# A change to a kernel

A Trainium2 kernel in Tile. Each change is traced through the code before it is run; then its result is given, and at the end why.

## The inputs

From the reference program:

~~~python
kernel_name = 'mk_flamingo_gated_d2_seqx_r8_1e4a97'
~~~

The reference program's inputs, by name, type and shape:

~~~text
x: float32 [16, 256, 128]
ctx_1024: float32 [16, 64, 128]
mask_BxS2_if1: int32 [16, 64]
mask_BxS2_ik0: int32 [16, 64]
g_xattn: float32 [2]
g_ffn: float32 [2]
L0_xattn_Wq: float32 [128, 128]
L0_xattn_Wk: float32 [128, 128]
L0_xattn_Wv: float32 [128, 128]
L0_xattn_Wo: float32 [128, 128]
L0_ffn_wqkv: float32 [2, 128, 1536]
L0_ffn_q_scale: float32 [2, 64]
L0_ffn_k_scale: float32 [2, 64]
L0_ffn_wo: float32 [2, 512, 128]
L0_ffn_ln_g: float32 [2, 128]
L0_ffn_ln_b: float32 [2, 128]
L0_ffn_w1: float32 [2, 128, 682]
L0_ffn_b1: float32 [2, 682]
L0_ffn_w2: float32 [2, 341, 128]
L0_ffn_b2: float32 [2, 128]
L1_xattn_Wq: float32 [128, 128]
L1_xattn_bq: float32 [128]
L1_xattn_Wk: float32 [128, 128]
L1_xattn_bk: float32 [128]
L1_xattn_Wv: float32 [128, 128]
L1_xattn_bv: float32 [128]
L1_xattn_Wfc: float32 [128, 128]
L1_xattn_bfc: float32 [128]
L1_ffn_router_w: float32 [8, 128]
L1_ffn_w1: float32 [128, 1536]
L1_ffn_w2: float32 [1536, 128]
~~~

## The kernel

This version passes the check below.

~~~python
from contextlib import ExitStack, contextmanager
import numpy as np
import concourse.bass as bass
import concourse.tile as tile
from concourse import mybir
from concourse.masks import make_identity
from concourse._compat import with_exitstack
F32 = mybir.dt.float32
BF16 = mybir.dt.bfloat16
I32 = mybir.dt.int32
U32 = mybir.dt.uint32
AF = mybir.ActivationFunctionType
ALU = mybir.AluOpType
AX = mybir.AxisListType
P = 128
B, S, D = 16, 256, 128
NT = B * S // P
SK = 64
XH, XD = 16, 8
LH, LD, W = 8, 64, 64
INNER = LH * LD
DEPTH = 2
HID = 341
HCH = [(0, 128), (128, 128), (256, 85)]
E = 8
MW = 1536
MCH = MW // P
FILL = -1.0e30
LN_EPS = 1e-5
def interleave(tasks, width):
    tasks, active, done = list(tasks), [], set()
    while tasks or active:
        while tasks and len(active) < width and done.issuperset(tasks[0][1]):
            key, _, gen = tasks.pop(0)
            active.append((key, gen))
        for item in list(active):
            try:
                next(item[1])
            except StopIteration:
                done.add(item[0])
                active.remove(item)
@with_exitstack
def flamingo_kernel(ctx: ExitStack, tc: tile.TileContext, a: dict, out: bass.AP):
    nc = tc.nc
    def pool(name, bufs, **kw):
        return ctx.enter_context(tc.tile_pool(name=name, bufs=bufs, **kw))
    const = pool("const", 1)
    wts = pool("wts", 1)
    resid = pool("resid", 1)
    small = pool("small", 4)
    ps_pools = {}
    @contextmanager
    def psum(tag, n_big, n_bank):
        with ExitStack() as st:
            for kind, n in (("big", n_big), ("bank", n_bank)):
                if n:
                    ps_pools[kind] = st.enter_context(
                        tc.tile_pool(name=f"{kind}_{tag}", bufs=n, space=bass.MemoryType.PSUM)
                    )
            yield
    def big(name):
        return ps_pools["big"].tile([P, 1024], F32, tag="big", name=name)
    def bank(name):
        return ps_pools["bank"].tile([P, 512], F32, tag="bank", name=name)
    prep_scope = ExitStack()
    prep = prep_scope.enter_context(tc.tile_pool(name="prep", bufs=1))
    prep_scope.enter_context(psum("prep", 0, 4))
    x_sb = resid.tile([P, NT, D], F32, tag="x", name="x_sb")
    x_in = a["x"].rearrange("b (t p) d -> p (b t) d", p=P)
    ctx_nat = prep.tile([P, B * SK // P, D], F32, tag="ctx_nat", name="ctx_nat")
    nc.scalar.dma_start(
        ctx_nat, a["ctx_1024"].rearrange("b k d -> (b k) d").rearrange("(t p) d -> p t d", p=P)
    )
    for q in range(4):
        nc.sync.dma_start(x_sb[:, 8 * q : 8 * q + 8, :], x_in[:, 8 * q : 8 * q + 8, :])
    NATS = [
        "L0_xattn_Wq", "L0_xattn_Wk", "L0_xattn_Wv", "L0_xattn_Wo",
        "L1_xattn_Wq", "L1_xattn_Wk", "L1_xattn_Wv", "L1_xattn_Wfc",
    ]
    w_nat = prep.tile([P, len(NATS), D], F32, tag="w_nat", name="w_nat")
    for i, n in enumerate(NATS):
        nc.scalar.dma_start(w_nat[:, i, :], a[n])
    rw_nat = prep.tile([E, D], F32, tag="rw_nat", name="rw_nat")
    nc.scalar.dma_start(rw_nat, a["L1_ffn_router_w"])
    g_raw = prep.tile([P, 4], F32, tag="g_raw", name="g_raw")
    nc.sync.dma_start(g_raw[:, 0:2], a["g_xattn"].unsqueeze(0).partition_broadcast(P))
    nc.sync.dma_start(g_raw[:, 2:4], a["g_ffn"].unsqueeze(0).partition_broadcast(P))
    mask_i = prep.tile([P, 2, B * SK], I32, tag="mask_i", name="mask_i")
    for i, n in enumerate(("mask_BxS2_if1", "mask_BxS2_ik0")):
        nc.sync.dma_start(
            mask_i[:, i, :],
            a[n].rearrange("b k -> (b k)").unsqueeze(0).partition_broadcast(P),
        )
    fill_c = prep.tile([3, 2], F32, tag="fill_c", name="fill_c")
    nc.sync.dma_start(fill_c, a["fill_parts"])
    rows = prep.tile([20, P], F32, tag="rows", name="rows")
    nc.vector.memset(rows, 0.0)
    for l in range(DEPTH):
        for ag in range(2):
            r = 6 * l + 3 * ag
            b1 = a["L0_ffn_b1"][l, ag * HID : (ag + 1) * HID]
            nc.sync.dma_start(rows[r : r + 2, :], b1[0:256].rearrange("(c p) -> c p", p=P))
            nc.sync.dma_start(rows[r + 2 : r + 3, 0:85], b1[256:HID].unsqueeze(0))
    nc.sync.dma_start(rows[12:14, :], a["L0_ffn_ln_g"])
    nc.sync.dma_start(rows[14:16, :], a["L0_ffn_ln_b"])
    nc.sync.dma_start(rows[16:18, :], a["L0_ffn_b2"])
    nc.sync.dma_start(rows[18:19, :], a["L1_xattn_bq"].unsqueeze(0))
    nc.sync.dma_start(rows[19:20, :], a["L1_xattn_bk"].unsqueeze(0))
    brow = const.tile([1, 2, P], F32, tag="brow", name="brow")
    nc.sync.dma_start(brow[:, 0, :], a["L1_xattn_bv"].unsqueeze(0))
    nc.sync.dma_start(brow[:, 1, :], a["L1_xattn_bfc"].unsqueeze(0))
    wqkv = wts.tile([P, DEPTH, 3 * INNER], F32, tag="wqkv", name="wqkv")
    wo = wts.tile([P, DEPTH, 4, D], F32, tag="wo", name="wo")
    w1 = wts.tile([P, DEPTH, 2 * HID], F32, tag="w1", name="w1")
    w2 = wts.tile([P, DEPTH, 3, D], F32, tag="w2", name="w2")
    for l in range(DEPTH):
        nc.sync.dma_start(wqkv[:, l, :], a["L0_ffn_wqkv"][l])
        nc.sync.dma_start(wo[:, l], a["L0_ffn_wo"][l].rearrange("(c p) d -> p c d", p=P))
        nc.sync.dma_start(w1[:, l, :], a["L0_ffn_w1"][l])
        nc.sync.dma_start(
            w2[:, l, 0:2, :], a["L0_ffn_w2"][l, 0:256].rearrange("(c p) d -> p c d", p=P)
        )
        nc.sync.dma_start(w2[0:85, l, 2, :], a["L0_ffn_w2"][l, 256:HID])
    rope = wts.tile([P, 2, 2, 2, LD], F32, tag="rope", name="rope")
    nc.sync.dma_start(
        rope.rearrange("p t c q d -> p t (c q d)"),
        a["rope"].rearrange("(t p) c q d -> p t (c q d)", p=P),
    )
    qk_scale = wts.tile([P, DEPTH, 2, LD], F32, tag="qk_scale", name="qk_scale")
    for i, n in enumerate(("L0_ffn_q_scale", "L0_ffn_k_scale")):
        for l in range(DEPTH):
            nc.sync.dma_start(qk_scale[:, l, i, :], a[n][l].unsqueeze(0).partition_broadcast(P))
    mw1 = wts.tile([P, MW], F32, tag="mw1", name="mw1")
    nc.sync.dma_start(mw1, a["L1_ffn_w1"])
    mw2 = wts.tile([P, MCH, D], F32, tag="mw2", name="mw2")
    nc.sync.dma_start(mw2, a["L1_ffn_w2"].rearrange("(c p) d -> p c d", p=P))
    ident = const.tile([P, P], F32, tag="ident", name="ident")
    make_identity(nc, ident)
    ident_bf = const.tile([P, P], BF16, tag="ident_bf", name="ident_bf")
    nc.vector.tensor_copy(ident_bf, ident)
    ones_bf = const.tile([3, P], BF16, tag="ones_bf", name="ones_bf")
    nc.vector.memset(ones_bf, 1.0)
    ones_row = const.tile([1, P], F32, tag="ones_row", name="ones_row")
    nc.vector.memset(ones_row, 1.0)
    neg_half = const.tile([P, 16], F32, tag="neg_half", name="neg_half")
    nc.gpsimd.memset(neg_half, -0.5)
    iota_e = const.tile([P, E], F32, tag="iota_e", name="iota_e")
    nc.gpsimd.iota(
        iota_e, pattern=[[1, E]], base=0, channel_multiplier=0,
        allow_small_or_imprecise_dtypes=True,
    )
    head_of = const.tile([P, XH], F32, tag="head_of", name="head_of")
    nc.gpsimd.memset(head_of, 1.0)
    nc.gpsimd.affine_select(
        out=head_of, in_=head_of, compare_op=ALU.is_ge, fill=0.0,
        base=0, pattern=[[-XD, XH]], channel_multiplier=1,
    )
    nc.gpsimd.affine_select(
        out=head_of, in_=head_of, compare_op=ALU.is_ge, fill=0.0,
        base=XD - 1, pattern=[[XD, XH]], channel_multiplier=-1,
    )
    causal = const.tile([P, SK], BF16, tag="causal", name="causal")
    nc.gpsimd.memset(causal, 0.0)
    nc.gpsimd.affine_select(
        out=causal, in_=causal, compare_op=ALU.is_ge, fill=FILL,
        base=0, pattern=[[-1, SK]], channel_multiplier=1,
    )
    lmask = const.tile([P, 2, P], BF16, tag="lmask", name="lmask")
    nc.gpsimd.memset(lmask, 0.0)
    for v in range(2):
        for wi in range(2):
            part = lmask[64 * wi : 64 * wi + 64, v, :]
            nc.gpsimd.affine_select(
                out=part, in_=part, compare_op=ALU.is_ge, fill=FILL,
                base=0, pattern=[[1, P]], channel_multiplier=-1,
            )
            nc.gpsimd.affine_select(
                out=part, in_=part, compare_op=ALU.is_ge, fill=FILL,
                base=W, pattern=[[-1, P]], channel_multiplier=1,
            )
    nc.gpsimd.memset(lmask[0:64, 0, 0:W], FILL)
    tg = const.tile([P, 4], F32, tag="tg", name="tg")
    nc.scalar.activation(tg, g_raw, AF.Tanh)
    mask_f = prep.tile([P, 2, B * SK], F32, tag="mask_f", name="mask_f")
    nc.vector.tensor_copy(mask_f, mask_i)
    pen = const.tile([3, 2, B * SK], BF16, tag="pen", name="pen")
    for i in range(2):
        nc.vector.tensor_scalar(
            pen[:, i, :], mask_f[0:3, i, :], 0.0, fill_c[:, i : i + 1], ALU.is_equal, ALU.mult
        )
    key_on = const.tile([P, B * SK], F32, tag="key_on", name="key_on")
    nc.vector.tensor_single_scalar(key_on, mask_f[:, 1, :], 0.0, op=ALU.not_equal)
    cols_ps = bank("cols_ps")
    nc.tensor.transpose(cols_ps[:, 0:20], rows, ident[0:20, 0:20])
    cols = const.tile([P, 20], F32, tag="cols", name="cols")
    nc.vector.tensor_copy(cols, cols_ps[:, 0:20])
    RSD = 1.0 / float(np.sqrt(np.float32(XD)))
    bq_s = const.tile([P, 1], F32, tag="bq_s", name="bq_s")
    nc.vector.tensor_scalar_mul(bq_s, cols[:, 18:19], RSD)
    wT = const.tile([P, len(NATS), D], F32, tag="wT", name="wT")
    for j in range(2):
        ps = bank(f"wT_ps{j}")
        for i in range(4):
            nc.tensor.transpose(ps[:, i * P : (i + 1) * P], w_nat[:, 4 * j + i, :], ident)
        nc.scalar.copy(wT[:, 4 * j : 4 * j + 4, :], ps.rearrange("p (i o) -> p i o", i=4))
    rw_ps = bank("rw_ps")
    nc.tensor.transpose(rw_ps[:, 0:E], rw_nat, ident[0:E, 0:E])
    rwT = const.tile([P, E], F32, tag="rwT", name="rwT")
    nc.vector.tensor_copy(rwT, rw_ps[:, 0:E])
    ctxT = const.tile([P, B, 2, SK], F32, tag="ctxT", name="ctxT")
    for j in range(2):
        ps = bank(f"ctxT_ps{j}")
        for i in range(4):
            nc.tensor.transpose(ps[:, i * P : (i + 1) * P], ctx_nat[:, 4 * j + i, :], ident)
        src = ps.rearrange("p (b k) -> p b k", k=SK)
        nc.scalar.copy(ctxT[:, 8 * j : 8 * j + 8, 0, :], src)
        nc.vector.tensor_copy(ctxT[:, 8 * j : 8 * j + 8, 1, :], src)
    prep_scope.close()
    def norm(src, dst, name):
        st = small.tile([P, 2, 6], F32, tag="st", name=f"st_{name}")
        mv = small.tile([P, 2, 2], F32, tag="mv", name=f"mv_{name}")
        for t in range(2):
            nc.vector.bn_stats(st[:, t, :], src[:, t, :])
            nc.vector.bn_aggr(mv[:, t, :], st[:, t, :])
        ve = small.tile([P, 2], F32, tag="ve", name=f"ve_{name}")
        nc.vector.tensor_scalar_add(ve, mv[:, :, 1], LN_EPS)
        rstd = small.tile([P, 2], F32, tag="rstd", name=f"rstd_{name}")
        nc.gpsimd.tensor_tensor(rstd, ve, neg_half[:, 0:2], ALU.pow)
        for t in range(2):
            nc.vector.tensor_scalar(
                dst[:, t, :], src[:, t, :], mv[:, t, 0:1], rstd[:, t : t + 1],
                ALU.subtract, ALU.mult,
            )
    def turn(dst_ps, src):
        for t in range(2):
            nc.tensor.transpose(dst_ps[:, t * P : (t + 1) * P], src[:, t, :], ident)
    def xattn(layer):
        Wq, Wk, Wv, Wo = (wT[:, 4 * layer + i, :] for i in range(4))
        biased = layer == 1
        with tc.tile_pool(name=f"xk{layer}", bufs=1) as kp, tc.tile_pool(
            name=f"xa{layer}", bufs=3
        ) as wp, psum(f"x{layer}", 2, 4):
            KT = kp.tile([P, B, SK], F32, tag="KT", name=f"KT{layer}")
            for j in range(2):
                ps = bank(f"KT_ps{layer}_{j}")
                nc.tensor.matmul(
                    ps, lhsT=Wk, rhs=ctxT[:, 8 * j : 8 * j + 8, 0, :], start=True, stop=True
                )
                dst = KT[:, 8 * j : 8 * j + 8, :].rearrange("p b k -> p (b k)")
                if biased:
                    nc.vector.scalar_tensor_tensor(
                        dst, ps, cols[:, 19:20], key_on[:, 512 * j : 512 * j + 512],
                        ALU.add, ALU.mult,
                    )
                else:
                    nc.vector.tensor_copy(dst, ps)
            V = kp.tile([P, B, LH, 2, XD + 1], F32, tag="V", name=f"V{layer}")
            nc.gpsimd.memset(V, 0.0)
            nc.gpsimd.memset(V[0:64, :, :, 0, XD], 1.0)
            nc.gpsimd.memset(V[64:128, :, :, 1, XD], 1.0)
            for b4 in range(0, B, 4):
                ps = bank(f"V_ps{layer}_{b4}")
                for i in range(4):
                    o = ps[:, i * P : (i + 1) * P]
                    nc.tensor.matmul(
                        o, lhsT=ctxT[:, b4 + i].rearrange("p u k -> p (u k)"), rhs=Wv,
                        start=True, stop=not biased,
                    )
                    if biased:
                        nc.tensor.matmul(o, lhsT=ones_row, rhs=brow[:, 0, :], start=False, stop=True)
                v = ps.rearrange("p (b r u d) -> p b r u d", b=4, r=LH, u=2)
                for i in range(4):
                    nc.scalar.copy(V[0:64, b4 + i, :, 0, 0:XD], v[0:64, i, :, 0, :])
                    nc.vector.tensor_copy(V[64:128, b4 + i, :, 1, 0:XD], v[64:128, i, :, 1, :])
            ready = {}
            def front(b):
                xn = wp.tile([P, 2, D], F32, tag="xn", name=f"xn{layer}_{b}")
                norm(x_sb[:, 2 * b : 2 * b + 2, :], xn, f"x{layer}_{b}")
                Kd = wp.tile([P, XH, SK], F32, tag="Kd", name=f"Kd{layer}_{b}")
                nc.gpsimd.tensor_tensor(
                    Kd,
                    KT[:, b, :].unsqueeze(1).to_broadcast([P, XH, SK]),
                    head_of.unsqueeze(2).to_broadcast([P, XH, SK]),
                    ALU.mult,
                )
                yield
                ps = bank(f"xnT_ps{layer}_{b}")
                turn(ps, xn)
                xnT = wp.tile([P, S], F32, tag="xnT", name=f"xnT{layer}_{b}")
                nc.vector.tensor_copy(xnT, ps[:, 0:S])
                yield
                psq = bank(f"QT_ps{layer}_{b}")
                nc.tensor.matmul(psq[:, 0:S], lhsT=Wq, rhs=xnT, start=True, stop=True)
                QT = wp.tile([P, S], F32, tag="QT", name=f"QT{layer}_{b}")
                if biased:
                    nc.scalar.activation(QT, psq[:, 0:S], AF.Identity, bias=bq_s, scale=RSD)
                else:
                    nc.scalar.activation(QT, psq[:, 0:S], AF.Copy, scale=RSD)
                ready[b] = QT, Kd
            def attend(b, t):
                QT, Kd = ready[b]
                n = f"{layer}_{b}_{t}"
                sc = big(f"sc{n}")
                for j in range(2):
                    o = sc[:, 512 * j : 512 * j + 512]
                    nc.tensor.matmul(
                        o, lhsT=ones_bf,
                        rhs=pen[:, layer, b * SK : (b + 1) * SK].unsqueeze(1).to_broadcast([3, 8, SK]),
                        start=True, stop=False,
                    )
                    if not biased and t == 0:
                        nc.tensor.matmul(
                            o, lhsT=ident_bf, rhs=causal.unsqueeze(1).to_broadcast([P, 8, SK]),
                            start=False, stop=False,
                        )
                    nc.tensor.matmul(
                        o, lhsT=QT[:, t * P : (t + 1) * P], rhs=Kd[:, 8 * j : 8 * j + 8, :],
                        start=False, stop=True,
                    )
                sc3 = sc.rearrange("p (h k) -> p h k", h=XH)
                mx = small.tile([P, XH], F32, tag="mx", name=f"mx{n}")
                nc.vector.tensor_reduce(mx, sc3, AX.X, ALU.max)
                nc.vector.tensor_scalar_max(mx, mx, 0.1 * FILL)
                yield
                pr = wp.tile([P, XH, SK], F32, tag="pr", name=f"pr{n}")
                nc.vector.tensor_tensor(
                    pr, sc3, mx.unsqueeze(2).to_broadcast([P, XH, SK]), ALU.subtract
                )
                nc.scalar.activation(pr, pr, AF.Exp)
                yield
                pT_ps = big(f"pT_ps{n}")
                for r in range(LH):
                    nc.tensor.transpose(
                        pT_ps[:, r * P : (r + 1) * P],
                        pr[:, 2 * r : 2 * r + 2, :].rearrange("p h k -> p (h k)"),
                        ident,
                    )
                pT = wp.tile([P, LH, P], F32, tag="pT", name=f"pT{n}")
                pT_f = pT.rearrange("p r q -> p (r q)")
                nc.scalar.copy(pT_f[:, 0:512], pT_ps[:, 0:512])
                nc.scalar.copy(pT_f[:, 512:1024], pT_ps[:, 512:1024])
                yield
                po = bank(f"po{n}")
                for r in range(LH):
                    nc.tensor.matmul(
                        po[:, r * 18 : r * 18 + 18], lhsT=pT[:, r, :],
                        rhs=V[:, b, r].rearrange("p u d -> p (u d)"),
                        start=True, stop=True,
                    )
                po3 = po[:, 0 : XH * 9].rearrange("p (h d) -> p h d", h=XH)
                rs = small.tile([P, XH], F32, tag="rs", name=f"rs{n}")
                nc.vector.reciprocal(rs, po3[:, :, XD])
                ot = wp.tile([P, XH, XD], F32, tag="ot", name=f"ot{n}")
                nc.vector.tensor_tensor(
                    ot, po3[:, :, 0:XD], rs.unsqueeze(2).to_broadcast([P, XH, XD]), ALU.mult
                )
                yield
                oT_ps = bank(f"oT_ps{n}")
                nc.tensor.transpose(oT_ps[:, 0:P], ot.rearrange("p h d -> p (h d)"), ident)
                oT = wp.tile([P, P], F32, tag="oT", name=f"oT{n}")
                nc.scalar.copy(oT, oT_ps[:, 0:P])
                yield
                pw = bank(f"pw{n}")
                nc.tensor.matmul(pw[:, 0:P], lhsT=oT, rhs=Wo, start=True, stop=not biased)
                if biased:
                    nc.tensor.matmul(
                        pw[:, 0:P], lhsT=ones_row, rhs=brow[:, 1, :], start=False, stop=True
                    )
                xt = x_sb[:, 2 * b + t, :]
                nc.vector.scalar_tensor_tensor(
                    xt, pw[:, 0:P], tg[:, layer : layer + 1], xt, ALU.mult, ALU.add
                )
            tasks = [(("f", 0), (), front(0))]
            for b in range(B):
                if b + 1 < B:
                    tasks.append((("f", b + 1), (), front(b + 1)))
                for t in range(2):
                    tasks.append((("a", b, t), (("f", b),), attend(b, t)))
            interleave(tasks, 4)
    def local_ffn():
        with ExitStack() as st:
            fixed = st.enter_context(tc.tile_pool(name="lfix", bufs=1))
            yT = fixed.tile([P, B, S], F32, tag="yT", name="yT")
            hbuf = [fixed.tile([P, W + S], F32, tag=f"hbuf{i}", name=f"hbuf{i}") for i in range(3)]
            kbuf = [fixed.tile([P, 4, W + S], F32, tag=f"kbuf{i}", name=f"kbuf{i}") for i in range(3)]
            for i in range(3):
                nc.gpsimd.memset(hbuf[i][:, 0 : W + 1], 0.0)
                nc.gpsimd.memset(kbuf[i][:, :, 0:W], 0.0)
            def first(b, wp):
                xn = wp.tile([P, 2, D], F32, tag="xn", name=f"xnf_{b}")
                norm(x_sb[:, 2 * b : 2 * b + 2, :], xn, f"f_{b}")
                yield
                ps = bank(f"y0_ps{b}")
                turn(ps, xn)
                nc.scalar.copy(yT[:, b, :], ps[:, 0:S])
            with tc.tile_pool(name="ln0", bufs=3) as wp, psum("ln0", 0, 3):
                interleave([(b, (), first(b, wp)) for b in range(B)], 3)
            for l in range(DEPTH):
                with tc.tile_pool(name=f"la{l}", bufs=2) as wp, psum(f"la{l}", 3, 2):
                    attention(l, yT, hbuf, kbuf, wp)
                with tc.tile_pool(name=f"lf{l}", bufs=3) as wp, psum(f"lf{l}", 0, 8):
                    interleave([(b, (), glu(l, b, yT, hbuf, wp)) for b in range(B)], 3)
    def shifted(l, b, yT, hbuf):
        hT = hbuf[b % 3]
        nc.gpsimd.tensor_copy(hT[0:64, W : W + S], yT[0:64, b, :])
        nc.gpsimd.tensor_copy(hT[64:128, W + 1 : W + S], yT[64:128, b, 0 : S - 1])
        return hT
    def attention(l, yT, hbuf, kbuf, wp):
        tab = wp.tile([P, 2, 2, 2, LD], F32, tag="tab", name=f"tab{l}", bufs=1)
        for t in range(2):
            for c in range(2):
                nc.vector.tensor_mul(tab[:, t, c], rope[:, t, c], qk_scale[:, l])
        ready = {}
        def front(b, t):
            n = f"{l}_{b}_{t}"
            if t == 0:
                qT = wp.tile([P, 4, S], F32, tag="qT", name=f"qT{l}_{b}", bufs=3)
                v = wp.tile([P, 4, INNER], F32, tag="v", name=f"v{l}_{b}", bufs=3)
                oT = wp.tile([P, 4, S], F32, tag="oT", name=f"loT{l}_{b}")
                ready[b] = shifted(l, b, yT, hbuf), qT, kbuf[b % 3], v, oT
            hT, qT, kT, v, _ = ready[b]
            qk = big(f"qk{n}")
            for j in range(2):
                nc.tensor.matmul(
                    qk[:, 512 * j : 512 * j + 512],
                    lhsT=hT[:, W + t * P : W + (t + 1) * P],
                    rhs=wqkv[:, l, 512 * j : 512 * j + 512],
                    start=True, stop=True,
                )
            u = wp.tile([P, 2, LH, LD], F32, tag="u", name=f"u{n}")
            nc.scalar.activation(u.rearrange("p q h d -> p (q h d)"), qk, AF.Square)
            ss = small.tile([P, 16], F32, tag="ss", name=f"ss{n}")
            nc.vector.tensor_reduce(ss, u.rearrange("p q h d -> p (q h) d"), AX.X, ALU.add)
            nc.vector.tensor_scalar_max(ss, ss, 1e-24)
            rn = small.tile([P, 16], F32, tag="rn", name=f"rn{n}")
            nc.gpsimd.tensor_tensor(rn, ss, neg_half, ALU.pow)
            yield
            for w in (2 * t, 2 * t + 1):
                ps = bank(f"v_ps{n}_{w}")
                nc.tensor.matmul(
                    ps, lhsT=hT[:, W * w : W * w + P], rhs=wqkv[:, l, 2 * INNER : 3 * INNER],
                    start=True, stop=True,
                )
                nc.scalar.copy(v[:, w, :], ps)
            yield
            qn = wp.tile([P, 2, LH, LD], F32, tag="qn", name=f"qn{n}")
            nc.vector.tensor_tensor(
                qn.rearrange("p q h d -> p (q h) d"),
                qk.rearrange("p (g d) -> p g d", d=LD),
                rn.unsqueeze(2).to_broadcast([P, 16, LD]),
                ALU.mult,
            )
            nc.gpsimd.tensor_tensor(
                u, qn, tab[:, t, 1].unsqueeze(2).to_broadcast([P, 2, LH, LD]), ALU.mult
            )
            nc.vector.tensor_tensor(
                qn, qn, tab[:, t, 0].unsqueeze(2).to_broadcast([P, 2, LH, LD]), ALU.mult
            )
            yield
            qg = qn.rearrange("p q h d -> p (q h) d")
            ug = u.rearrange("p q h d -> p (q h) d")
            nc.vector.tensor_add(qg[:, :, 0:32], qg[:, :, 0:32], ug[:, :, 32:64])
            nc.vector.tensor_add(qg[:, :, 32:64], qg[:, :, 32:64], ug[:, :, 0:32])
            yield
            ps = big(f"qkT_ps{n}")
            qf = qn.rearrange("p q h d -> p (q h d)")
            for i in range(8):
                nc.tensor.transpose(ps[:, i * P : (i + 1) * P], qf[:, i * P : (i + 1) * P], ident)
            ps4 = ps.rearrange("p (i c) -> p i c", c=P)
            nc.scalar.copy(qT[:, :, t * P : (t + 1) * P], ps4[:, 0:4, :])
            nc.scalar.copy(kT[:, :, W + t * P : W + (t + 1) * P], ps4[:, 4:8, :])
        def attend(b, t):
            n = f"{l}_{b}_{t}"
            _, qT, kT, v, oT = ready[b]
            sc = big(f"lsc{n}")
            for par in range(2):
                nc.tensor.matmul(
                    sc[:, 512 * par : 512 * par + 512], lhsT=ident_bf,
                    rhs=lmask[:, t, :].unsqueeze(1).to_broadcast([P, 4, P]),
                    start=True, stop=False,
                )
            for r in range(4):
                for wi in range(2):
                    w = 2 * t + wi
                    for par in range(2):
                        c0 = 512 * par + r * P
                        nc.tensor.matmul(
                            sc[64 * wi : 64 * wi + 64, c0 : c0 + P],
                            lhsT=qT[64 * par : 64 * par + 64, r, W * w : W * w + W],
                            rhs=kT[64 * par : 64 * par + 64, r, W * w : W * w + P],
                            start=False, stop=(r == 3),
                        )
            sc3 = sc.rearrange("p (g c) -> p g c", c=P)
            mx = small.tile([P, LH], F32, tag="lmx", name=f"lmx{n}")
            nc.vector.tensor_reduce(mx, sc3, AX.X, ALU.max)
            yield
            pr = wp.tile([P, LH, P], F32, tag="pr", name=f"lpr{n}")
            nc.vector.tensor_tensor(
                pr, sc3, mx.unsqueeze(2).to_broadcast([P, LH, P]), ALU.subtract
            )
            nc.scalar.activation(pr, pr, AF.Exp)
            yield
            sm = small.tile([P, LH], F32, tag="sm", name=f"sm{n}")
            nc.vector.tensor_reduce(sm, pr, AX.X, ALU.add)
            rs = small.tile([P, LH], F32, tag="lrs", name=f"lrs{n}")
            nc.vector.reciprocal(rs, sm)
            nc.gpsimd.tensor_tensor(pr, pr, rs.unsqueeze(2).to_broadcast([P, LH, P]), ALU.mult)
            yield
            ps = big(f"lpT_ps{n}")
            for g in range(LH):
                nc.tensor.transpose(ps[:, g * P : (g + 1) * P], pr[:, g, :], ident)
            pT = wp.tile([P, LH, P], F32, tag="pT", name=f"lpT{n}")
            pT_f = pT.rearrange("p g q -> p (g q)")
            nc.scalar.copy(pT_f[:, 0:512], ps[:, 0:512])
            nc.scalar.copy(pT_f[:, 512:1024], ps[:, 512:1024])
            yield
            po = bank(f"lpo{n}")
            for r in range(4):
                for wi in range(2):
                    for par in range(2):
                        h = 2 * r + par
                        nc.tensor.matmul(
                            po[64 * par : 64 * par + 64, r * P + W * wi : r * P + W * wi + W],
                            lhsT=v[:, 2 * t + wi, LD * h : LD * h + LD],
                            rhs=pT[:, 4 * par + r, W * wi : W * wi + W],
                            start=True, stop=True,
                        )
            nc.scalar.copy(oT[:, :, t * P : (t + 1) * P], po.rearrange("p (r q) -> p r q", r=4))
            if t == 0:
                return
            yield
            pw = bank(f"lpw{l}_{b}")
            for r in range(4):
                nc.tensor.matmul(
                    pw[:, 0:S], lhsT=wo[:, l, r, :], rhs=oT[:, r, :],
                    start=(r == 0), stop=(r == 3),
                )
            nc.vector.tensor_add(yT[:, b, :], pw[:, 0:S], yT[:, b, :])
        tasks = [(("f", 0, t), (), front(0, t)) for t in range(2)]
        for b in range(B):
            for t in range(2):
                if b + 1 < B:
                    tasks.append((("f", b + 1, t), (), front(b + 1, t)))
                need = [("f", b, 0), ("f", b, 1)]
                if t == 1:
                    need.append(("a", b, 0))
                tasks.append((("a", b, t), need, attend(b, t)))
        interleave(tasks, 4)
    def glu(l, b, yT, hbuf, wp):
        n = f"{l}_{b}"
        hT = shifted(l, b, yT, hbuf)
        ht_ps = bank(f"ht_ps{n}")
        turn(ht_ps, hT[:, W : W + S].rearrange("p (t q) -> p t q", t=2))
        yield
        hn = wp.tile([P, 2, D], F32, tag="hn", name=f"hn{n}")
        norm(ht_ps[:, 0:S].rearrange("p (t d) -> p t d", t=2), hn, f"g{n}")
        yield
        hn_ps = bank(f"hn_ps{n}")
        turn(hn_ps, hn)
        hnT = wp.tile([P, S], F32, tag="hnT", name=f"hnT{n}")
        nc.scalar.activation(
            hnT, hn_ps[:, 0:S], AF.Identity,
            bias=cols[:, 14 + l : 15 + l], scale=cols[:, 12 + l : 13 + l],
        )
        yield
        hh = wp.tile([P, 3, S], F32, tag="hh", name=f"hh{n}")
        for c, (o, m) in enumerate(HCH):
            ps = bank(f"ag{n}_{c}")
            for ag in range(2):
                nc.tensor.matmul(
                    ps[0:m, ag * S : (ag + 1) * S],
                    lhsT=w1[:, l, ag * HID + o : ag * HID + o + m], rhs=hnT,
                    start=True, stop=True,
                )
            r = 6 * l + c
            gl = wp.tile([P, S], F32, tag="gl", name=f"gl{n}_{c}")
            nc.scalar.activation(
                gl[0:m, :], ps[0:m, S : 2 * S], AF.Gelu, bias=cols[0:m, r + 3 : r + 4]
            )
            nc.vector.scalar_tensor_tensor(
                hh[0:m, c, :], ps[0:m, 0:S], cols[0:m, r : r + 1], gl[0:m, :],
                ALU.add, ALU.mult,
            )
            yield
        po = bank(f"po{n}")
        for c, (o, m) in enumerate(HCH):
            nc.tensor.matmul(
                po[:, 0:S], lhsT=w2[0:m, l, c, :], rhs=hh[0:m, c, :],
                start=(c == 0), stop=(c == 2),
            )
        nc.vector.scalar_tensor_tensor(
            yT[:, b, :], po[:, 0:S], cols[:, 16 + l : 17 + l], yT[:, b, :], ALU.add, ALU.add
        )
        if l < DEPTH - 1:
            return
        yield
        ps = bank(f"yt_ps{b}")
        turn(ps, yT[:, b, :].rearrange("p (t q) -> p t q", t=2))
        xt = x_sb[:, 2 * b : 2 * b + 2, :]
        nc.vector.scalar_tensor_tensor(
            xt, ps[:, 0:S].rearrange("p (t d) -> p t d", t=2), tg[:, 2:3], xt,
            ALU.mult, ALU.add,
        )
    def experts():
        out_v = out.rearrange("b (t p) d -> p (b t) d", p=P)
        with tc.tile_pool(name="moe", bufs=3) as wp, psum("moe", 2, 4):
            def one(b):
                xn = wp.tile([P, 2, D], F32, tag="xn", name=f"mxn{b}")
                norm(x_sb[:, 2 * b : 2 * b + 2, :], xn, f"m{b}")
                yield
                ps = bank(f"mxT_ps{b}")
                turn(ps, xn)
                xnT = wp.tile([P, S], F32, tag="xnT", name=f"mxT{b}")
                nc.vector.tensor_copy(xnT, ps[:, 0:S])
                yield
                pl = bank(f"pl{b}")
                for t in range(2):
                    nc.tensor.matmul(
                        pl[:, t * E : (t + 1) * E], lhsT=xnT[:, t * P : (t + 1) * P], rhs=rwT,
                        start=True, stop=True,
                    )
                prob = wp.tile([P, 2, E], F32, tag="prob", name=f"prob{b}")
                nc.scalar.activation(
                    prob.rearrange("p t e -> p (t e)"), pl[:, 0 : 2 * E], AF.Sigmoid
                )
                comb = wp.tile([P, 2, E], F32, tag="comb", name=f"comb{b}")
                for t in range(2):
                    top = small.tile([P, 8], F32, tag="top", name=f"top{b}_{t}")
                    nc.vector.max(top, prob[:, t, :])
                    idx = small.tile([P, 8], U32, tag="idx", name=f"idx{b}_{t}")
                    nc.vector.max_index(idx, top, prob[:, t, :])
                    idf = small.tile([P, 2], F32, tag="idf", name=f"idf{b}_{t}")
                    nc.vector.tensor_copy(idf, idx[:, 0:2])
                    ws = small.tile([P, 1], F32, tag="ws", name=f"ws{b}_{t}")
                    nc.vector.tensor_add(ws, top[:, 0:1], top[:, 1:2])
                    nc.vector.tensor_scalar_add(ws, ws, 1e-20)
                    nc.vector.reciprocal(ws, ws)
                    wn = small.tile([P, 2], F32, tag="wn", name=f"wn{b}_{t}")
                    nc.vector.tensor_scalar_mul(wn, top[:, 0:2], ws)
                    c1 = small.tile([P, E], F32, tag="c1", name=f"c1{b}_{t}")
                    nc.vector.tensor_scalar(
                        c1, iota_e, idf[:, 0:1], wn[:, 0:1], ALU.is_equal, ALU.mult
                    )
                    c2 = small.tile([P, E], F32, tag="c2", name=f"c2{b}_{t}")
                    nc.vector.tensor_scalar(
                        c2, iota_e, idf[:, 1:2], wn[:, 1:2], ALU.is_equal, ALU.mult
                    )
                    nc.vector.tensor_add(comb[:, t, :], c1, c2)
                yield
                h = wp.tile([P, MCH, S], F32, tag="h", name=f"h{b}")
                for c in range(0, MCH, 2):
                    ps = bank(f"h_ps{b}_{c}")
                    for i in range(2):
                        nc.tensor.matmul(
                            ps[:, i * S : (i + 1) * S],
                            lhsT=mw1[:, (c + i) * P : (c + i + 1) * P], rhs=xnT,
                            start=True, stop=True,
                        )
                    hc = h[:, c : c + 2, :].rearrange("p c q -> p (c q)")
                    nc.scalar.activation(hc, ps, AF.Relu)
                    nc.gpsimd.tensor_tensor(hc, hc, hc, ALU.mult)
                    if c % 4:
                        yield
                for t in range(2):
                    y = big(f"y{b}_{t}")
                    for e in range(E):
                        cs = [e] if e < 4 else [2 * e - 4, 2 * e - 3]
                        for c in cs:
                            nc.tensor.matmul(
                                y[:, e * D : (e + 1) * D], lhsT=h[:, c, t * P : (t + 1) * P],
                                rhs=mw2[:, c, :], start=(c == cs[0]), stop=(c == cs[-1]),
                            )
                    yield
                    yc = wp.tile([P, E, D], F32, tag="yc", name=f"yc{b}_{t}")
                    nc.vector.tensor_tensor(
                        yc, y.rearrange("p (e d) -> p e d", e=E),
                        comb[:, t, :].unsqueeze(2).to_broadcast([P, E, D]), ALU.mult,
                    )
                    acc = wp.tile([P, D], F32, tag="acc", name=f"acc{b}_{t}")
                    nc.vector.tensor_reduce(acc, yc.rearrange("p e d -> p d e"), AX.X, ALU.add)
                    xt = x_sb[:, 2 * b + t, :]
                    nc.vector.scalar_tensor_tensor(xt, acc, tg[:, 3:4], xt, ALU.mult, ALU.add)
                nc.sync.dma_start(
                    out_v[:, 2 * b : 2 * b + 2, :], x_sb[:, 2 * b : 2 * b + 2, :]
                )
            interleave([(b, (), one(b)) for b in range(B)], 3)
    stages = globals().get("STAGES", 4)
    xattn(0)
    if stages > 1:
        local_ffn()
    if stages > 2:
        xattn(1)
    if stages > 3:
        experts()
    else:
        nc.sync.dma_start(out.rearrange("b (t p) d -> p (b t) d", p=P), x_sb)
_INS = [
    "x", "ctx_1024", "mask_BxS2_if1", "mask_BxS2_ik0", "g_xattn", "g_ffn",
    "L0_xattn_Wq", "L0_xattn_Wk", "L0_xattn_Wv", "L0_xattn_Wo",
    "L0_ffn_wqkv", "L0_ffn_q_scale", "L0_ffn_k_scale", "L0_ffn_wo", "L0_ffn_ln_g",
    "L0_ffn_ln_b", "L0_ffn_w1", "L0_ffn_b1", "L0_ffn_w2", "L0_ffn_b2",
    "L1_xattn_Wq", "L1_xattn_bq", "L1_xattn_Wk", "L1_xattn_bk", "L1_xattn_Wv",
    "L1_xattn_bv", "L1_xattn_Wfc", "L1_xattn_bfc",
    "L1_ffn_router_w", "L1_ffn_w1", "L1_ffn_w2",
]
def _rope_tables():
    f = np.float32
    half = np.arange(0, LD, 2, dtype=f)
    inv_freq = (f(1.0) / f(10000.0) ** (half / f(LD))).astype(f)
    t = np.arange(S, dtype=f)
    ang = t[:, None] * inv_freq[None, :]
    base = (half + f(0.4 * LD)) / f(1.4 * LD)
    power = (t - f(S // 2)) / f(W // 2)
    scale = base[None, :] ** power[:, None]
    tabs = np.zeros((S, 2, 2, LD), f)
    for i, sc in enumerate((f(8.0) * scale, f(1.0) / scale)):
        c, s = np.cos(ang) * sc, np.sin(ang) * sc
        tabs[:, 0, i, :] = np.concatenate([c, c], 1)
        tabs[:, 1, i, :] = np.concatenate([s, -s], 1)
    return tabs
def _fill_parts():
    parts = np.zeros((3, 2), np.float32)
    parts[0, 0] = FILL
    rest = np.float32(-1.0e10)
    for i in range(3):
        top = (np.array([rest]).view(np.uint32) & np.uint32(0xFFFF0000)).view(np.float32)[0]
        parts[i, 1] = top
        rest = rest - top
    return parts
def kernel(**inputs):
    import concourse.bacc as _bacc
    import concourse.tile as _tile
    from concourse.bass_utils import run_bass_kernel_spmd as _run
    nc = _bacc.Bacc("TRN2", target_bir_lowering=False, num_devices=1)
    given = {n: np.ascontiguousarray(inputs[n]) for n in _INS}
    given["rope"] = _rope_tables()
    given["fill_parts"] = _fill_parts()
    arrays, aps = {}, {}
    for n, v in given.items():
        arrays[f"in_{n}_dram"] = v
        aps[n] = nc.dram_tensor(
            f"in_{n}_dram", v.shape, mybir.dt.from_np(v.dtype), kind="ExternalInput"
        ).ap()
    out = nc.dram_tensor("out_0_dram", (B, S, D), F32, kind="ExternalOutput").ap()
    with _tile.TileContext(nc) as tc:
        flamingo_kernel(tc, aps, out)
    r = _run(nc, [arrays], core_ids=[0])
    return r.results[0]["out_0_dram"]
~~~

## The check

Each version is built for the chip and then run in the instruction-level simulator with its race detector on. The run must end, and the outputs must be finite and agree with the reference within bounds. A version can fail by a data race, a semaphore race, a deadlock, NaN or inf, wrong values, a read of memory that it has not written, or a refusal by the build. The simulator fills memory that was never written with NaN and refuses most reads of bytes that still belong to an earlier tile. Tile gives a tile its slot at its first write; tiles of one tag take their slots in the order in which the code first writes them, while other ready work may be reordered; a deadlock over slots is found when the kernel is built. The race detector takes semaphore waits and drains, with what follows from them, as order. Queue order serves between TensorE's matmuls and transposes, except in the row-tile case below; on another engine it does not order a compute instruction's write after an earlier compute instruction's read, whatever the distance. It also counts as data races, when nothing orders them, two engines on one PSUM bank and 32-partition quadrant, reads included; two matmuls from different row tiles of one tiling mode into one bank and quadrant; and two Pool instructions in which different Q7 cores both read or both write the same 16 partitions, the cores being counted from each operand's start partition. A wait on an engine's compute instruction covers its earlier compute instructions. Most reads of SBUF or PSUM bytes last written under another tensor's name are refused, padding included.

## Change 1, to the kernel above

~~~diff
--- before.py
+++ after.py
@@ -683,7 +683,7 @@
                 nc.sync.dma_start(
                     out_v[:, 2 * b : 2 * b + 2, :], x_sb[:, 2 * b : 2 * b + 2, :]
                 )
-            interleave([(b, (), one(b)) for b in range(B)], 3)
+            interleave([(b, (), one(b)) for b in range(B)], 4)
     stages = globals().get("STAGES", 4)
     xattn(0)
     if stages > 1:
~~~

### Trace

1. The diff has one hunk: the last argument of `interleave` in `experts` goes from 3 to 4. No tile, shape, index or pool line changes. What moves is the emission order, and with it how many `one(b)` bodies are open at once over the `moe` pool (`bufs=3`: `xn`, `xnT`, `prob`, `comb`, `h`, `yc`, `acc`), `small` (4 slots a tag), and PSUM `psum("moe", 2, 4)`: two `big`, four `bank`.

2. Emission order. `while tasks and len(active) < width and done.issuperset(tasks[0][1])` has empty needs, so b = 0, 1, 2, 3 all start before any `next`. Each sweep then advances all four by one yield.
   - Sweep 1: norm into xn0, xn1, xn2, xn3.
   - Sweep 2: mxT_ps0 and xnT0, through mxT_ps3 and xnT3.
   - Sweep 3: pl0, prob0, comb0, through pl3, prob3, comb3.
   - Sweep 4: h_ps0_0, h_ps0_2, then b = 1, 2, 3.
   - Sweeps 5 and 6: c = 4, 6 and c = 8, 10 for each b.

   With width 3 the fourth body opened only after b = 0 had emitted everything.

3. PSUM space: `psum("moe", 2, 4)` is 2 × 2 banks plus 4 × 1 bank, eight in all and unchanged. SBUF pool sizes do not depend on the width, so nothing grows there.

4. Do the `small` tags hold four bodies? `st`, `mv`, `ve`, `rstd` have four slots, and the norm of each b finishes its own uses without needing a later body. `top`, `idx`, `c1` and the rest are consumed inside the same sweep. b = 4's norm reuses slots whose readers are all earlier. These tags close on their own.

5. Does xn3 block? It is the fourth `xn` in three slots, so it waits for the last reader of xn0, the transposes in `turn(ps, xn)` for b = 0. Those are emitted in sweep 2, after xn3's write, but need only xn0, `ident` and bank mxT_ps0. No earlier `bank` tile depends on xn3, and ready work may be reordered. xn0 is therefore freed and xn3 gets its slot. This wait resolves.

6. Does xnT3 block? `nc.vector.tensor_copy(xnT, ps[:, 0:S])` for b = 3 is the fourth first write of tag `xnT`, with three slots. It needs xnT0 released. The readers of xnT0 are the two pl0 matmuls and every `lhsT=mw1[:, (c + i) * P : (c + i + 1) * P], rhs=xnT`, for c = 0 to 10. So the release requires h_ps0_0 through h_ps0_10 to be written, in sweeps 4 to 6.

7. Can those h matmuls run ahead of xnT3? They write tiles of tag `bank`. The order of first writes in that tag is mxT_ps0..3, pl0, pl1, pl2, pl3, then h_ps0_0. The first write of pl3 is `lhsT=xnT[:, t * P : (t + 1) * P], rhs=rwT` for b = 3, which reads xnT3. Since tiles of one tag get first writes in code order, h_ps0_0 cannot take a slot before pl3 has. The chain is: xnT3 waits for xnT0's release; that waits for h_ps0_0; that waits in tag order for pl3; pl3 waits for xnT3. This is a cycle.

8. Could another slot break it? xnT1 and xnT2 are read by h_ps1_* and h_ps2_*, which also follow pl3 in `bank` order. Free banks do not help either: mxT_ps3 holds one while awaiting its copy, and the other three may be empty, yet the next tile in line is pl3. No schedule escapes.

9. Remaining places: `h` and `comb` likewise have three slots for four bodies, with h0 read only by the y matmuls after sweep 6. Those tags would be under the same pressure later but are never reached. Values, operands and engines of every instruction are untouched, so no new legality question or uninitialised read arises.

10. Weighing: the only fault found is the slot cycle among `xnT` and `bank`, and it is met on every schedule. Slot cycles surface when the kernel is built, before any simulated race or value could show. The forecast is a deadlock in `experts` at the fourth `xnT`.

Verdict before the run: it deadlocks (chance of passing: 5 in 100).

### Result

The version deadlocked.

~~~text
DeadlockException: Deadlock detected!
Tile mxT3_12234 (needed by I-12235, InstTensorCopy from kernel.py::614) is waiting for a slot of tag 'xnT' of pool 'moe' (bufs=3); all of that tag's slots are held by mxT0_12219, mxT1_12224, mxT2_12229.
Tile mxn7_12707 (needed by I-12718, InstTensorScalarPtr from kernel.py::230) is waiting for a slot of tag 'xn' of pool 'moe' (bufs=3); all of that tag's slots are held by mxn4_12668, mxn5_12681, mxn6_12694.
Tile mv_m11_13213 (needed by I-13215, InstBNStatsAggregate from kernel.py::224) is waiting for a slot of tag 'mv' of pool 'small' (bufs=4); all of that tag's slots are held by mv_m10_13200, mv_m7_12709, mv_m8_13174, mv_m9_13187.
Tile st_m15_13716 (needed by I-13718, InstBNStats from kernel.py::223) is waiting for a slot of tag 'st' of pool 'small' (bufs=4); all of that tag's slots are held by st_m11_13212, st_m12_13677, st_m13_13690, st_m14_13703.
If the tiles on a line above must be live at the same time, raise bufs= for their tag or give some of them another tag.
  line 745, in kernel: with _tile.TileContext(nc) as tc:
~~~

## Trying a fix

Step 7 found it: mxT3_12234 is xnT3, and mxT0_12219, mxT1_12224, mxT2_12229 hold the three xnT slots. Width 4 needs four slots; h and comb, named in step 9, close similar cycles. The pool's bufs serves all three.

~~~diff
--- before.py
+++ after.py
@@ -604,5 +604,5 @@
     def experts():
         out_v = out.rearrange("b (t p) d -> p (b t) d", p=P)
-        with tc.tile_pool(name="moe", bufs=3) as wp, psum("moe", 2, 4):
+        with tc.tile_pool(name="moe", bufs=4) as wp, psum("moe", 2, 4):
             def one(b):
                 xn = wp.tile([P, 2, D], F32, tag="xn", name=f"mxn{b}")
~~~

Four bodies now own four slots each of xnT, comb and h, so pl3, the h_ps tiles and yc3_0 need no later release. The two big slots still turn over, since yc0_0 and yc1_0 need nothing from y2_0 or y3_0. The pool grows from about 56 to 75 KiB a partition; with roughly 87 KB resident this fits. PSUM stays at eight banks. Remaining risk is a scheduling surprise. Chance of passing: 93 in 100.

The patched version passed the check.

The run confirms that `bufs=4` on pool `moe` lets the build finish and the outputs agree at width 4; it was not run on a chip. It does not show that `h` and `comb` needed the fourth slot, since no run tested `xnT` alone. The patch cures the fault and keeps the whole change, adding no order. It gives up SBUF: 19,072 bytes more a partition, 5,696 of them for `xn`, `prob`, `yc` and `acc`.

## Why change 1 failed

The deciding rule, from the check's text, is that tiles of one tag are first written in code order, whatever slots stand free. The run's message names only the `xnT` side; the `bank` side is read from the code.

Before the change, width 3 protected these lines: the fourth body opened only after body 0 had emitted all its reads, so three slots sufficed.

On a chip. The build stops while the instructions are being ordered, so no program exists and nothing reaches a chip.

The trace in hindsight. Steps 6 to 8 decided it; the message confirms the fourth `xnT` and its three holders. Step 5 is borne out too: `mxn4` to `mxn6` hold `xn`, so `mxn3` got its slot and gave it up.

Step 9 is false in "h0 read only by the y matmuls after sweep 6": `nc.gpsimd.tensor_tensor(hc, hc, hc, ALU.mult)` also reads it, in sweeps 4 to 6.

The pressure that step 9 names looks real with three slots at width 4. `y0_1` reads h0 and follows `y3_0` in tag `big`, while `y3_0` needs h3. For `comb`, `yc0_1` reads the first tile and follows `yc3_0` in tag `yc`, while `yc3_0` needs the fourth. Neither was run alone; the patched version gives both tags four slots.

To carry over. When the interleave width of generator bodies is raised, compare it with `bufs` of every tag whose tile lives across yields, and follow the oldest tile's last reader through the first-write order of the tags it writes.
